# A change to a kernel

A Trainium2 kernel in raw Bass. Each change is traced through the code before it is run; then its result is given, and at the end why.

## The inputs

From the reference program:

~~~python
kernel_name = 'mk_hybrid_d1_jaxref_r8_591ad9'
~~~

The reference program's inputs, by name, type and shape:

~~~text
L0_attn_a_hidden_states: float32 [8, 512, 128]
L0_attn_a_ln_weight: float32 [128]
L0_attn_a_ln_bias: float32 [128]
L0_attn_a_k_weight: float32 [512, 128]
L0_attn_a_q_weight: float32 [512, 128]
L0_attn_a_bias: float32 [128]
L0_attn_b_w_qkv: float32 [384, 128]
L0_attn_b_w_out: float32 [128, 128]
L0_ffn_gate_w: float32 [128, 8]
L0_ffn_gate_b: float32 [8]
L0_ffn_w1: float32 [8, 128, 512]
L0_ffn_b1: float32 [8, 512]
L0_ffn_w2: float32 [8, 512, 128]
L0_ffn_b2: float32 [8, 128]
L0_ffn_ws1: float32 [128, 512]
L0_ffn_bs1: float32 [512]
L0_ffn_ws2: float32 [512, 128]
L0_ffn_bs2: float32 [128]
~~~

## The kernel

This version passes the check below. Parts that the changes do not touch are left out, as marked.

~~~python
from contextlib import ExitStack
import numpy as np
import concourse.bass as bass
from concourse import mybir
ALU = mybir.AluOpType
ACT = mybir.ActivationFunctionType
F32 = mybir.dt.float32
F16 = mybir.dt.float16
BF16 = mybir.dt.bfloat16
U32 = mybir.dt.uint32
I32 = mybir.dt.int32
AX = mybir.AxisListType
RMAX = bass.bass_isa.ReduceOp.max
P = 128
LN_EPS = 1e-5
HEADS, HEAD_DIM = 16, 8
E = 8
TPG = 4
GT = TPG * P
HB = 4
X_SCALE = 1024.0
ROW = 2 * P + 4
AT_DEST, AT_GATE = 2 * P, 2 * P + 2
HALF_PI = float(np.pi / 2)
CLIP = float(np.float32(1.0 - 1e-6))
ROOT_MAX = float(1.0 / np.sqrt(1.0 - CLIP * CLIP))
GUARD = float((1e-12 * np.pi ** 9) ** 2)
CHUNKS = 8
RS_TILES = 2
RU = RS_TILES * P
RING = 6
TERMS = ((0, 0), (0, 1), (0, 2), (1, 0), (1, 1), (2, 0))
def wait(engine, semaphore, value):
    if isinstance(value, int) and value <= 0:
        return
    engine.wait_ge(semaphore, value)
def settle(engine, passed):
    engine.sem_inc(passed, 1)
def steps(engine, count, unroll, parts, table=None):
    most = max(lag for lag, _ in parts)
    first = unroll * (1 + -(-max(0, most - 1) // unroll)) if unroll > 2 else 2 * -(-(most + 1) // 2)
    loops = max(0, (count - first) // unroll)
    def straight(s):
        for lag, part in parts:
            u = s - lag
            if 0 <= u < count:
                part(u, u // unroll, u % unroll, *(table(u, 1) if table else ()))
    if loops < 2:
        for s in range(count + most):
            straight(s)
        return
    for s in range(first):
        straight(s)
    with engine.Fori(0, loops) as i:
        known = {}
        for k in range(unroll):
            for lag, part in parts:
                c = (k - lag) % unroll
                h = i + (first + k - lag - c) // unroll
                if table and k - lag not in known:
                    known[k - lag] = table(i * unroll + (first + k - lag), 1)[0]
# ... lines 62 to 67 stand in the diff
            if 0 <= n - lag < count:
                part(n - lag)
LIN_ORDER = ((1, "state"), (2, "project"), (3, "gate_turn"), (0, "turn_x"), (1, "out"), (0, "kv"), (0, "q"),
             (3, "gate"), (1, "turn_out"))
LIN_RING = {"kv": "A", "out": "A", "turn_out": "A", "turn_x": "B", "state": "B", "gate_turn": "B",
            "q": "C", "project": "C", "gate": "C"}
FIRST_ORDER = ((6, "gate_turn"), (0, "value"), (6, "gate"))
FIRST_RING = {"gate_turn": "B", "value": "C", "gate": "C"}
# ... lines 76 to 82 left out
def first_turns(groups):
    t = Turns()
    for n in range(2 * groups + max(lag for lag, _ in FIRST_ORDER)):
        for lag, what in FIRST_ORDER:
            if 0 <= n - lag < 2 * groups and (n - lag) % 2:
                t.take(what, (n - lag) // 2, FIRST_RING[what])
    return t.turn
def lin_turns(groups):
    t = Turns()
    for n in range(groups + max(lag for lag, _ in LIN_ORDER)):
        for lag, what in LIN_ORDER:
            if 0 <= n - lag < groups:
                if (what, n - lag) == ("project", groups // 2 + 1):
                    for slot in range(2):
                        t.take("route", slot, "C")
                t.take(what, n - lag, LIN_RING[what])
    return t.turn
def by_units(count, parts):
    for n in range(2 * count + max(lag for lag, *_ in parts)):
        for lag, part, *whole in parts:
            if 0 <= n - lag < 2 * count and (whole or (n - lag) % 2):
                part(n - lag if whole else (n - lag) // 2)
def build(nc, x_in, ln_w, ln_b, k_w, q_w, a_bias, w_qkv, w_out, gate_w, gate_b,
          w1, b1, w2, b2, ws1, bs1, ws2, bs2, out):
    B, S, D = x_in.shape
    NG = B * S // GT
    NT = NG * TPG
    TOK = NT * P
    assert D == P and S == GT
    REGION = TOK + RU
    UNITS = (2 * TOK + E * (RU - 1)) // RU
    TABLE = -(-UNITS // 4) * 4
    SPARE = UNITS - 2 * TOK // RU
    HT = NT // 2
    PADS = E + SPARE
    NA = 2 * NG
    EARLY = 4
    FULL_UNITS = -(-(TOK - E * (RU - 1)) // RU)
    assert FULL_UNITS >= RING
    WE = (E + 1) * HB * P
    KB = len(TERMS) * (E + 1)
    routed = nc.dram_tensor("routed_rows", [E * REGION + SPARE * RU, ROW // 2], I32).ap()
    results = nc.dram_tensor("expert_results", [2 * TOK + PADS * RU, D], F32).ap()
    ctx = ExitStack()
    with ctx:
# ... lines 128 to 131 left out
        X = sb("X", [P, NT, D])
        big = sb("big", [P, NA * 1024])
# ... lines 134 to 158 left out
        ident, onesf = sb("ident", [P, P]), sb("onesf", [P, P])
        identh, identb = sb("identh", [P, P], F16), sb("identb", [P, P], BF16)
        onesb, before = sb("onesb", [P, P], BF16), sb("before", [P, P], BF16)
        mask = sb("mask", [P, D + HEADS])
        iota_e, region_of = sb("iota_e", [P, 1, E]), sb("region_of", [P, E])
        down_e = sb("down_e", [P, 1, E])
        chain_on = sb("chain_on", [P, E, NT // 2])
        unit_no = sb("unit_no", [P, TABLE])
# ... lines 167 to 188 left out
        XR = quarters.bitcast(F16).rearrange("p (t n) -> p t n", t=NT)
        XHL = carve([4 * TPG * ROW]).bitcast(F16).rearrange("p (r t c n) -> p r t c n", r=4, t=TPG, c=2)
# ... lines 191 to 196 left out
        UM = carve([2 * E, TABLE])
# ... lines 198 to 217 left out
        CN, CNI, NTI = sb("CN", [P, 2, E]), sb("CNI", [P, 2, E], I32), sb("NTI", [P, 2, E], I32)
        PADF, PADI = sb("PADF", [P, E]), sb("PADI", [P, E], I32)
        NTF, CUM, JUMP = sb("NTF", [P, 2, E]), sb("CUM", [P, 2 * E]), sb("JUMP", [P, 2 * E])
        LEN, jump_base = sb("LEN", [P, 2, E]), sb("jump_base", [P, 2 * E])
        UE, UR = sb("UE", [P, TABLE]), sb("UR", [P, TABLE])
        URI = sb("URI", [P, TABLE], I32)
        UW, UB = sb("UW", [P, TABLE], I32), sb("UB", [P, TABLE], I32)
# ... lines 225 to 232 left out
        TAIL = carve([RING * RS_TILES * (ROW - 2 * P) // 2]).bitcast(F16).rearrange("p (u r n) -> p u r n", u=RING,
                                                                                   r=RS_TILES)
        YT = RR[:].rearrange("p k n -> p (k n)")[:, 0:RING * RU].rearrange("p (u r d) -> p u r d", u=RING, r=RS_TILES)
        HH3 = HHF.rearrange("p r n -> p (r n)")[:, 0:3 * HB * RU].rearrange("p (u n) -> p u n", u=3)
        HL3 = HLF.rearrange("p r n -> p (r n)")[:, 0:3 * HB * RU].rearrange("p (u n) -> p u n", u=3)
        DG = sb("DG", [P, RING, RS_TILES, 2], U32)
        YG = RR
        assert carved[0] <= NA * 1024, carved[0]
# ... lines 241 to 243 left out
        assert carved[0] <= 9 * 1024, carved[0]
# ... lines 245 to 248 left out
        assert carved[0] <= routing_at, (carved[0], routing_at)
# ... lines 250 to 254 left out
        assert carved[0] <= NA * 1024, carved[0]
# ... lines 256 to 258 left out
        def up_out(k, b):
            if k % 3 == 2:
                return PBk[b // 2][:, b % 2 * RU:(b % 2 + 1) * RU]
            return PA[k % 3][:, b * RU:(b + 1) * RU]
        def down_out(k):
            return PC[k % 2][:, 0:RU]
# ... lines 265 to 268 left out
        USES = [("setup", (0, 0), (1, 1), (1, 0)),
                ("query", (0, 0), (per, per), (per, per)),
                ("score", (NA // 2, NA // 2), (0, 0), (0, 0)),
                ("first", (1, 1), (per, per), (2 * per, 2 * per))]
        for layer in range(2):
# ... lines 274 to 276 left out
            USES += [(f"shared{layer}", (NA // 2, NA // 2), (per, per), (per, per)),
# ... lines 278 to 291 left out
        for n in range(NG + 2):
            for lag, norm in ((0, 2), (2, 3)):
                if 0 <= n - lag < NG:
                    norm_turn[norm, n - lag] = len(norm_turn)
# ... lines 296 to 299 left out
        def turns(layer, k):
            return layer * (-(-(UNITS - k) // RING))
        def used(ring, part, slot):
            n = 0
            for name, *rings in USES:
                if name == part:
                    return n
                n += rings["ABC".index(ring)][slot]
            raise ValueError(part)
        def read(ring, part, slot, n):
            return used(ring, part, slot) + n + 1
        names = """x_first x_second kw_loaded small_loaded w1_loaded w2_loaded consts_made
# ... lines 312 to 317 left out
            xh_ready xl_ready xt_ready gate_ready route_step pm_ready counts_ready places_ready
            gap_ready th_ready routed_out_ready rows_ready
            cb_parts cbt_ready b2_loaded b2_steps scattered0 scattered1 scattered2 scattered3
            h1_ready hh_ready hl_ready y_ready y_copied y_turned
            table_step table_ready pads_made pads_stored
            xt_turned0 xt_turned1 xt_turned2 xt_turned3 xt_turned4 xt_turned5
            tail_loaded0 tail_loaded1 tail_loaded2 tail_loaded3 tail_loaded4 tail_loaded5
            rh_ready gelu_done rhh_ready rhl_ready ro_ready dst_ready out_done
            result_stored0 result_stored1 result_stored2 result_stored3 result_stored4 result_stored5
# ... lines 327 to 333 stand in the diff
        CONSTS, SCALE_STEPS, TABLE_STEPS, SMALL = 33, 10, 17, 10
        def roots(norm):
            return norm + 2
        xt_turned = [s[f"xt_turned{i}"] for i in range(RING)]
        tail_loaded = [s[f"tail_loaded{i}"] for i in range(RING)]
        yg_loaded = [s[f"yg_loaded{i}"] for i in range(4)]
        scattered = [s[f"scattered{i}"] for i in range(4)]
        result_stored = [s[f"result_stored{i}"] for i in range(RING)]
        def angles_done(engine, n, h, k):
            engine.wait_ge(a_read[k % 2], read("A", "score", k % 2, 2 * h + k // 2))
        def z_slot(n):
            at = (n + NA - CHUNKS + 1) % NA
# ... lines 346 to 351 left out
        def table_values(engine_type, table, stride):
            def values(u, n):
                _, found = nc.values_load_multi_w_load_instructions(
                    table[0:1, bass.ds(u, n)], [engine_type], min_val=0, max_val=(E - 1) * stride,
                    skip_runtime_bounds_check_because="the table's experts are clamped")
# ... lines 357 to 360 left out
        def _(sp):
            grouped = X[:].rearrange("p (g t) d -> p g t d", t=TPG)
            for half, name in enumerate(("x_first", "x_second")):
                mine = slice(half * NG // 2, (half + 1) * NG // 2)
                sp.dma_start(grouped[:, mine, :, :], x_view[:, mine, :, :]).then_inc(s[name], 16)
            sp.dma_start(KW[:], k_w.rearrange("(b p) d -> p b d", p=P)).then_inc(s["kw_loaded"], 16)
            small = [(LNW[:], ln_w.unsqueeze(1)), (LNB[:], ln_b.unsqueeze(1)),
# ... lines 368 to 373 left out
            for dst, src in small:
                sp.dma_start(dst, src).then_inc(s["small_loaded"], 16)
            assert len(small) == SMALL
            sp.dma_start(w1_stage[:, 0:E * HB * P].rearrange("p (e n) -> p e n", e=E),
                         w1.rearrange("e d n -> d e n")).then_inc(s["w1_loaded"], 16)
            sp.dma_start(w1_stage[:, E * HB * P:WE], ws1).then_inc(s["w1_loaded"], 16)
            sp.dma_start(w2_stage[:, 0:E * HB * P].rearrange("p (e h d) -> p e h d", e=E, h=HB),
                         w2.rearrange("e (h p) d -> p e h d", p=P)).then_inc(s["w2_loaded"], 16)
            sp.dma_start(w2_stage[:, E * HB * P:WE].rearrange("p (h d) -> p h d", h=HB),
                         ws2.rearrange("(h p) d -> p h d", p=P)).then_inc(s["w2_loaded"], 16)
            for i in range(len(TERMS)):
                at = i * (E + 1)
                sp.dma_start(B2A[at:at + E, :], b2).then_inc(s["b2_loaded"], 16)
                sp.dma_start(B2A[at + E:at + E + 1, :],
                             bs2.rearrange("(a d) -> a d", a=1)).then_inc(s["b2_loaded"], 16)
            for layer in range(2):
                def store_pad(row, n):
                    tiles = routed[bass.ds(row, RU), :].rearrange("(r p) n -> p r n", p=P)
                    zeros = pad_zeros[:].unsqueeze(1).to_broadcast([P, RS_TILES, P])
                    sp.dma_start(tiles[:, :, 0:P], zeros).then_inc(s["pads_stored"], 16)
                    sp.dma_start(tiles[:, :, P:ROW // 2], pad_tails[:, n, :, :]).then_inc(s["pads_stored"], 16)
                if layer == 0:
# ... lines 396 to 404 stand in the diff
                    sp.wait_ge(s["pads_stored"], 32 * (E * (layer + 1) + SPARE))
                    for k in range(4):
                        sp.wait_ge(scattered[k], 16 * 2 * TPG * (NG // 4) * (layer + 1))
                def load_rows(u, h, k):
                    wait(sp, s["rh_ready"], layer * UNITS + u - RING + 1)
                    wait(sp, s["dst_ready"], layer * UNITS + u - RING + 1)
                    row = sp.value_load(URI[0:1, bass.ds(u, 1)], min_val=0,
                                        max_val=E * REGION + (SPARE - 1) * RU)
                    unit = routed[bass.ds(row, RU), :].bitcast(F16)
                    sp.dma_start_transpose(XT2[:, k, :, :], unit[:, 0:2 * P]).then_inc(xt_turned[k], 16)
                    sp.dma_start(TAIL[:, k, :, :].bitcast(I32),
                                 routed[bass.ds(row, RU), P:ROW // 2].rearrange(
                                     "(r p) n -> p r n", p=P)).then_inc(tail_loaded[k], 16)
                    if isinstance(u, int) and u == RING - 1:
                        all_rows_stored()
                steps(sp, UNITS, RING, [(0, load_rows)])
                for k in range(RING):
                    sp.wait_ge(result_stored[k], 16 * RS_TILES * turns(layer + 1, k))
                def load_results(g, h, k):
                    wait(sp, s["x_moe"], layer * NG + g - 3)
                    sp.dma_start(YG[:, bass.ds(k, 1), :],
                                 results_view[:, bass.ds(g, 1), :]).then_inc(yg_loaded[k], 16)
                steps(sp, NG, 4, [(0, load_results)])
            def store(g, h, k):
                sp.wait_ge(s["x_moe"], NG + 1 + g)
                sp.dma_start(out_view[:, bass.ds(g, 1), :, :],
                             grouped[:, bass.ds(g, 1), :, :]).then_inc(s["stored"], 16)
            steps(sp, NG, 2, [(0, store)])
            sp.wait_ge(s["stored"], 16 * NG)
        @block.gpsimd
        def _(pool):
# ... lines 436 to 447 left out
            const(pool.memset(onesf[:], 1.0))
# ... lines 449 to 453 left out
            for view, inner in ((heads, [[0, HEAD_DIM]]), (mask[:, D:D + HEADS], [])):
                const(pool.affine_select(out=view, in_=view, compare_op=ALU.is_ge, fill=0.0, base=0,
                                         pattern=[[-HEAD_DIM, HEADS]] + inner, channel_multiplier=1))
                const(pool.affine_select(out=view, in_=view, compare_op=ALU.is_ge, fill=0.0,
# ... lines 458 to 461 left out
            const(pool.tensor_scalar(region_of[:], iota_e[:, 0, :], float(REGION), None, ALU.mult))
            const(pool.tensor_scalar(down_e[:, 0, :], iota_e[:, 0, :], -1.0, float(E), ALU.mult, ALU.add))
            const(pool.memset(jump_base[:], float(REGION)))
            const(pool.memset(jump_base[:, E - 1:E], float(REGION - E * REGION)))
            const(pool.memset(chain_on[:], 1.0))
            const(pool.memset(chain_on[:, :, 0:1], 0.0))
            const(pool.iota(iota_i[:], pattern=[[1, TABLE]], base=0, channel_multiplier=0))
            const(pool.tensor_copy(unit_no[:], iota_i[:]))
# ... lines 470 to 474 left out
            const(pool.affine_select(out=term_of[:], in_=term_of[:], compare_op=ALU.is_ge, fill=0.0, base=0,
                                     pattern=[[-(E + 1), len(TERMS)]], channel_multiplier=1))
            const(pool.affine_select(out=term_of[:], in_=term_of[:], compare_op=ALU.is_ge, fill=0.0, base=E,
                                     pattern=[[E + 1, len(TERMS)]], channel_multiplier=-1))
            for a, b in ((0, 3), (0, 5), (1, 4)):
                const(pool.tensor_tensor(out=term_of[:, a:a + 1], in0=term_of[:, a:a + 1],
                                         in1=term_of[:, b:b + 1], op=ALU.add))
            assert made[0] == CONSTS, made[0]
            def power(dst, src, n):
                return pool.tensor_tensor(out=dst, in0=src, in1=halfneg[:].to_broadcast([P, n]), op=ALU.pow)
# ... lines 485 to 491 left out
            pool.iota(pad_tails[:, :, :, 0:1], pattern=[[RU, PADS], [P, RS_TILES], [0, 1]], base=2 * TOK,
# ... lines 493 to 495 left out
            def add_bias(g, h, k):
                pool.wait_ge(s["xn_done"], g + 1)
                pool.tensor_tensor(out=X[:, bass.ds(g * TPG, TPG), :], in0=X[:, bass.ds(g * TPG, TPG), :],
                                   in1=ABIAS[:].unsqueeze(1).to_broadcast([P, TPG, D]),
                                   op=ALU.add).then_inc(s["bias_added"], 1)
            pool.wait_ge(s["small_loaded"], 16 * SMALL)
            steps(pool, NG, 2, [(0, add_bias)])
# ... lines 503 to 509 left out
                                   ALU.max).then_inc(s["rx_ready"], 1)
                pool.wait_ge(s["rx_ready"], g * 2 + 1)
                power(RX[:, slot, :], RX[:, slot, :], TPG).then_inc(s["rx_ready"], 1)
            def group_root(g, norm):
                pool.wait_ge(s["eps_added"], norm_turn[norm, g] + 1)
                power(RS[:, g * TPG:(g + 1) * TPG], VA[:, g * TPG:(g + 1) * TPG],
                      TPG).then_inc(s["root_made"], 1)
# ... lines 517 to 522 stand in the diff
                            pool.indirect_dma_start(
                                routed, bass.IndirectOffsetOnAxis(ap=SLQ[:, slot, t, c:c + 1], axis=0),
                                XHL[:, slot, t, c, :].bitcast(I32), None).then_inc(scattered[slot], 16)
                gates_done = ("gate_ready", (layer + 1) * NG)
                routing_done = ("routed_out_ready", 2 * (layer + 1))
                def summed(n):
                    return "y_ready", layer * NG + n
                behind = {2: gates_done, 3: routing_done, 4: summed(1), 5: summed(2), 6: summed(4), 7: summed(5)}
                def paced(g):
                    if g in behind:
                        signal, count = behind[g]
                        pool.wait_ge(s[signal], count)
# ... lines 535 to 564 left out
                def store_results(u, h, k):
# ... lines 566 to 568 left out
                    for r in range(RS_TILES):
                        pool.indirect_dma_start(
                            results, bass.IndirectOffsetOnAxis(ap=DG[:, k, r, 0:1], axis=0),
                            YT[:, k, r, :], None).then_inc(result_stored[k], 16)
                steps(pool, UNITS, RING, [(0, store_results)])
        @block.scalar
        def _(act):
# ... lines 576 to 607 left out
            def score_angles(n):
                if 0 <= n < NA:
# ... lines 610 to 616 left out
            for n in range(NA + 3):
# ... lines 618 to 627 left out
            def angle(n):
# ... lines 629 to 649 left out
            for n in (NA - 2, NA - 1):
                angles_done(act, n, n // 4, n % 4)
            for layer in range(2):
                def shared_gelu(n, h, k, early=False):
                    if isinstance(n, int) and n < EARLY and not early:
                        return
                    m = layer * NA + n
# ... lines 657 to 663 left out
                def lin_exp_kv(g):
# ... lines 665 to 671 left out
                    act.activation(VF[:, k, :, 0:D], kv[:, :, D:2 * D], ACT.Copy).then_inc(a_read[k], 1)
# ... lines 673 to 679 left out
                def lin_turn_out(g):
# ... lines 681 to 683 left out
                    act.activation(OT[k], PA[k][:, 0:GT], ACT.Copy).then_inc(a_read[k], 1)
                def shifted(rows, g):
                    for t in range(g * TPG, (g + 1) * TPG):
                        last = act.activation(rows[:, t - g * TPG, :], X[:, t, :], ACT.Identity,
                                              scale=RS[:, t:t + 1], bias=VB[:, t:t + 1])
                    return last
                def lin_normalise(g):
                    act.wait_ge(s["shift_made"], norm_turn[2, g] + 1)
                    wait(act, s["l_xt"], g - 1)
                    shifted(LXN[:, g % 2, :, :], g).then_inc(s["l_xn"], 1)
                def lin_turn_x(g):
# ... lines 695 to 697 left out
                    act.activation(LXT[:, k, :], PBk[k][:], ACT.Copy).then_inc(b_read[k], 1)
                def gate_normalise(g):
                    act.wait_ge(s["shift_made"], norm_turn[1 + 2 * layer, g] + 1)
                    wait(act, s["xl_ready"], layer * NG + g - 1)
                    shifted(XNG[:, g % 2, :, :], g).then_inc(s["g_xn"], 1)
                def gate_hi(g):
                    act.wait_ge(s["g_xn"], NG + g + 1)
                    act.activation(XR[:, g * TPG:(g + 1) * TPG, 0:D], XNG[:, g % 2, :, :], ACT.Copy,
                                   scale=X_SCALE).then_inc(s["xh_ready"], 1)
                def gate_turn(g):
                    k = g % 2
# ... lines 709 to 714 stand in the diff
                    act.activation(TH[:, tiles], DD[:, tiles], ACT.Tanh, scale=0.5).then_inc(s["th_ready"], 1)
                def first_gap(g):
                    if g == NG - 1:
                        gap(0)
                wait(act, s["hl_ready"], layer * NA)
                wait(act, s["rhl_ready"], layer * UNITS)
                wait(act, s["h1_ready"], layer * NA)
                wait(act, s["xl_ready"], layer * NG)
                wait(act, s["rows_ready"], layer * NG)
# ... lines 724 to 740 stand in the diff
                    g, slot = 2 * h + k // 2, k // 2
                    act.wait_ge(s["cbt_ready"], layer * NG + g + 1)
                    wait(act, s["y_ready"], layer * NG + g - 1)
                    act.activation(CT[:, slot, :, :].rearrange("p t c -> p (t c)"),
                                   PBk[slot][:].bitcast(BF16)[0:KB, 0:GT], ACT.Copy).then_inc(b_read[slot], 1)
                act.wait_ge(s["routed_out_ready"], 2 * (layer + 1))
                def copy_sums(n, h, k):
                    if k % 2 == 0:
                        return
                    g, slot = 2 * h + k // 2, k // 2
# ... lines 751 to 757 stand in the diff
                    wait(act, s["rhl_ready"], m - 2)
                    settle(act, s["act_passed"])
                    for b in range(HB):
                        ins = act.activation(HF[:, k % 3, b * RU:(b + 1) * RU], up_out(k, b),
                                             ACT.Gelu, scale=INV1, bias=B1T[:, bass.ds(b1_at + b, 1)])
                    ins.then_inc(s["gelu_done"], 1)
                act.wait_ge(s["table_ready"], layer + 1)
                act.wait_ge(s["hl_ready"], (layer + 1) * NA)
                steps(act, UNITS, RING, [(0, routed_gelu)],
                      table_values(mybir.EngineType.Activation, UB, HB))
        @block.tensor
        def _(pe):
# ... lines 770 to 786 left out
            def query_sum(g, h, k):
                pe.wait_ge(s["ysq_a"], g + 1)
                wait(pe, c_read[k], used("C", "query", k) + h)
                pe.matmul(PC[k][:], onesf[:], YSQ[:, k, :]).then_inc(s["norm_a"], 1)
# ... lines 791 to 800 left out
            for n in range(NA + 2):
# ... lines 802 to 818 left out
            for layer in range(2):
                def lin_turn_x(g):
                    k = g % 2
                    pe.wait_ge(s["l_xn"], g + 1)
# ... lines 823 to 871 left out
                def gate_rows_turn(g):
                    k = g % 2
                    pe.wait_ge(s["xl_ready"], layer * NG + g + 1)
                    wait(pe, b_read[k], (lin_free if layer else first_free)("gate_turn", g))
# ... lines 876 to 881 left out
                def gate_logits(g):
                    k = g % 2
                    pe.wait_ge(b_read[k], (lin_read if layer else first_read)("gate_turn", g))
# ... lines 885 to 932 left out
                def gate_turn(n, h, k):
# ... lines 934 to 972 left out
                def routed_up(u, h, k, w_at):
                    m = layer * UNITS + u
                    pe.wait_ge(xt_turned[k], 16 * (turns(layer, k) + h + 1))
# ... lines 976 to 984 left out
                def routed_down(u, h, k, w_at):
# ... lines 986 to 989 left out
                    for r in range(RS_TILES):
                        o = down_out(k)[:, r * D:(r + 1) * D]
                        for b in range(HB):
                            rows = slice(b * RU + r * P, b * RU + (r + 1) * P)
# ... lines 994 to 999 left out
                pe.wait_ge(s["table_ready"], layer + 1)
# ... lines 1001 to 1003 left out
        def _(dve):
            xg = lambda g: bass.ds(g * TPG, TPG)
# ... lines 1006 to 1016 left out
                def step(ins):
                    stat_steps[0] += 1
                    ins.then_inc(s["stat_step"], 1)
                    dve.wait_ge(s["stat_step"], stat_steps[0])
# ... lines 1021 to 1097 left out
            def scales():
# ... lines 1099 to 1118 left out
                dve.scalar_tensor_tensor(GS[:, 1, :], GWT[:], SG, GS[:, 0, :], ALU.mult,
                                         ALU.subtract).then_inc(s["gate_split"], 1)
            def weight_rest(c):
# ... lines 1122 to 1124 left out
                dve.scalar_tensor_tensor(lo[:, part_], stage[:, part_], scale_, hi[:, part_], ALU.mult,
                                         ALU.subtract).then_inc(s["w_split"], 1)
# ... lines 1127 to 1133 left out
            for n in range(NA + 4):
# ... lines 1135 to 1141 left out
                if n == 3:
                    dve.wait_ge(s["peak_made"], 2 * NG)
                    dve.tensor_reduce(amax[:, 0:2], peaks[:], AX.X, ALU.max).then_inc(s["amax_made"], 1)
# ... lines 1145 to 1155 left out
                def step(ins):
                    steps_[0] += 1
                    ins.then_inc(s["b2_steps"], 1)
                    dve.wait_ge(s["b2_steps"], steps_[0])
# ... lines 1160 to 1191 left out
            for layer in range(2):
                sp_ = f"shared{layer}"
                def combine(g, h, k, of=layer):
# ... lines 1195 to 1199 left out
                    dve.tensor_tensor(x, y[:, :, 0, :], x, ALU.add).then_inc(s["x_moe1"], 1)
                    dve.wait_ge(s["x_moe1"], n + 1)
                    dve.tensor_tensor(x, y[:, :, 1, :], x, ALU.add).then_inc(s["x_moe"], 1)
                def moments(g, norm):
# ... lines 1204 to 1208 left out
                    last.then_inc(s["aggr_done"], 1)
                    dve.wait_ge(s["aggr_done"], n + 1)
                    dve.tensor_scalar(VA[:, tiles], MV[:, tiles, 1], LN_EPS, None,
                                      ALU.add).then_inc(s["eps_added"], 1)
                def shift(g, norm):
                    n, tiles = norm_turn[norm, g], slice(g * TPG, (g + 1) * TPG)
                    dve.wait_ge(s["root_made"], n + 1)
                    dve.scalar_tensor_tensor(VB[:, tiles], MV[:, tiles, 0], -1.0, RS[:, tiles], ALU.mult,
                                             ALU.mult).then_inc(s["shift_made"], 1)
# ... lines 1218 to 1224 left out
                def lin_elu_k(g):
                    k = g % 2
                    dve.wait_ge(s["l_ke"], g + 1)
                    dve.scalar_tensor_tensor(KF[:, k, :, :].rearrange("p t d -> p (t d)"), KM[:, k, :],
                                             1.0, KP[:, k, :, :].rearrange("p t d -> p (t d)"), ALU.min,
                                             ALU.add).then_inc(s["l_kf"], 1)
                def lin_elu_q(g):
                    k = g % 2
                    dve.wait_ge(c_read[k], lin_read("q", g))
                    dve.scalar_tensor_tensor(QF[:, k, :], QM[:, k, :], 1.0, QP[:, k, :], ALU.min,
                                             ALU.add).then_inc(s["l_qf"], 1)
# ... lines 1236 to 1256 left out
                def lin_add(g):
                    k = g % 2
                    dve.wait_ge(s["l_fin"], g + 1)
                    dve.tensor_tensor(X[:, xg(g), :], PC[k][:].rearrange("p (t d) -> p t d", t=TPG),
                                      X[:, xg(g), :], ALU.add).then_inc(c_read[k], 1)
# ... lines 1262 to 1268 left out
                def gate_logits(g):
                    logits(g, g // 2, g % 2, "")
                    if g == NG // 2 - 1:
                        routing(0)
                        rows(0)
                    if NG // 2 <= g < NG - 1:
                        rows(g - NG // 2 + 1)
# ... lines 1276 to 1280 left out
                def first_hi(g):
                    dve.wait_ge(s["g_xn"], g + 1)
                    dve.tensor_scalar(XR[:, xg(g), 0:D], XNG[:, g % 2, :, :], X_SCALE, None,
                                      ALU.mult).then_inc(s["xh_ready"], 1)
                def lo_part(g, h, k, half):
                    n = layer * NG + g
                    dve.wait_ge(s["xh_ready"], n + 1)
                    dve.scalar_tensor_tensor(XR[:, xg(g), D:2 * D], XNG[:, k, :, :], X_SCALE,
                                             XR[:, xg(g), 0:D], ALU.mult,
                                             ALU.subtract).then_inc(s["xl_ready"], 1)
                def logits(g, h, k, half):
                    n = layer * NG + g
                    dve.wait_ge(s["gate_ready"], n + 1)
                    dve.scalar_tensor_tensor(
                        LG[:, xg(g), :], PC[k][:, 0:TPG * E].rearrange("p (t e) -> p t e", t=TPG), INVG,
                        GB[:].unsqueeze(1).to_broadcast([P, TPG, E]), ALU.mult, ALU.add).then_inc(c_read[k], 1)
                def routing(half):
# ... lines 1298 to 1301 left out
                    def step(*several):
                        n[0] += 1
                        several[-1].then_inc(s["route_step"], 1)
                        dve.wait_ge(s["route_step"], n[0])
                    def each(a, c):
                        return a[:, mine, c:c + 1].to_broadcast([P, HT, E])
# ... lines 1308 to 1310 left out
                    down = down_e[:].to_broadcast([P, HT, E])
                    lg = LG[:, mine, :]
                    step(dve.tensor_reduce(MX[:, mine, 0], lg, AX.X, ALU.max))
                    step(dve.tensor_tensor(OH[:, 0, :, :], lg, each(MX, 0), ALU.is_equal))
                    step(dve.tensor_tensor(OH[:, 0, :, :], OH[:, 0, :, :], down, ALU.mult))
                    step(dve.tensor_reduce(IXF[:, mine, 0], OH[:, 0, :, :], AX.X, ALU.max))
                    step(dve.tensor_tensor(OH[:, 0, :, :], down, each(IXF, 0), ALU.is_equal))
                    step(dve.scalar_tensor_tensor(lg, OH[:, 0, :, :], -3e38, lg, ALU.mult, ALU.add))
                    step(dve.tensor_reduce(MX[:, mine, 1], lg, AX.X, ALU.max))
                    dve.tensor_tensor(DD[:, mine], MX[:, mine, 0], MX[:, mine, 1],
                                      ALU.subtract).then_inc(s["gap_ready"], 1)
                    step(dve.tensor_tensor(OH[:, 1, :, :], lg, each(MX, 1), ALU.is_equal))
                    step(dve.tensor_tensor(OH[:, 1, :, :], OH[:, 1, :, :], down, ALU.mult))
                    step(dve.tensor_reduce(IXF[:, mine, 1], OH[:, 1, :, :], AX.X, ALU.max))
                    step(dve.tensor_tensor(OH[:, 1, :, :], down, each(IXF, 1), ALU.is_equal))
                    dve.tensor_tensor(PM[:, mine, :], OH[:, 0, :, :], OH[:, 1, :, :], ALU.add).then_inc(s["pm_ready"], 1)
                    dve.wait_ge(s["th_ready"], done)
                    step(*[dve.tensor_scalar(GW[:, mine, c], TH[:, mine], 0.5 - c, 0.5, ALU.mult, ALU.add)
# ... lines 1329 to 1331 left out
                    step(dve.tensor_tensor(CB[:, mine, 0:E], CB2[:, 0, :, :], CB2[:, 1, :, :], ALU.add))
                    dve.wait_ge(s["counts_ready"], done)
                    counts, counts_read, counts_free = route_bank(layer, half, 0)
                    places, places_read, places_free = route_bank(layer, half, 1)
                    tiles = counts[:, 0:HT * E].rearrange("p (t e) -> p e t", t=HT)
                    step(dve.tensor_copy(D1[:, :, 0], PADF[:] if half else region_of[:]),
                         dve.tensor_copy(D1[:, :, 1:HT], tiles[:, :, 0:HT - 1]))
                    step(dve.tensor_tensor_scan(EX.rearrange("p e t -> p (e t)"),
                                                chain_on[:].rearrange("p e t -> p (e t)"),
                                                D1[:].rearrange("p e t -> p (e t)"), 0.0, ALU.mult, ALU.add))
                    dve.tensor_tensor(PADF[:], EX[:, :, HT - 1], tiles[:, :, HT - 1],
                                      ALU.add).then_inc(counts_read, 1)
                    dve.wait_ge(s["places_ready"], done)
                    dve.tensor_tensor(PLACE, places[:, 0:HT * E].rearrange("p (t e) -> p t e", t=HT),
                                      EX.rearrange("p e t -> p t e"), ALU.add).then_inc(places_read, 1)
                    dve.wait_ge(counts_read, counts_free + 1)
                    dve.wait_ge(places_read, places_free + 1)
                    if half == 0:
                        dve.tensor_tensor(CN[0:1, 0, :], PADF[0:1], region_of[0:1], ALU.subtract)
                    step(*[dve.tensor_tensor(SLT[:, c, :, :], PLACE, OH[:, c, :, :], ALU.mult)
                           for c in range(2)])
                    for c in range(2):
                        ins = dve.tensor_reduce(SLF[:, mine, c], SLT[:, c, :, :], AX.X, ALU.add)
                    ins.then_inc(s["routed_out_ready"], 1)
                    assert n[0] == done * ROUTE_STEPS, n[0]
                    dve.wait_ge(s["routed_out_ready"], done)
                def rows(g):
# ... lines 1359 to 1366 stand in the diff
                                    GW[:, xg(g), :].unsqueeze(3))
                    dve.tensor_copy(SLQ[:, slot, :, :], SLF[:, xg(g), :]).then_inc(s["rows_ready"], 1)
                def gate_parts(half):
                    done = [(2 * layer + half) * GATE_STEPS]
                    mine = slice(half * HT, (half + 1) * HT)
                    def step(ins):
                        done[0] += 1
                        ins.then_inc(s["cb_parts"], 1)
                        dve.wait_ge(s["cb_parts"], done[0])
# ... lines 1376 to 1378 left out
                    def times(a, n):
                        return a.unsqueeze(2).to_broadcast([P, HT, n, E + 1])
# ... lines 1381 to 1383 left out
                    step(dve.tensor_tensor(CBR[:], CB[:, mine, :], CB6[:, mine, 0:E + 1], ALU.subtract))
                    step(dve.tensor_copy(block(3, 2), times(CBR[:], 2)))
                    step(dve.tensor_tensor(CBR[:], CBR[:], CB6[:, mine, 3 * (E + 1):4 * (E + 1)], ALU.subtract))
                    step(dve.tensor_copy(CB6[:, mine, 5 * (E + 1):KB], CBR[:]))
                    assert done[0] == (2 * layer + half + 1) * GATE_STEPS
                def shared_split(n, h, k):
                    m, slot = layer * NA + n, k // 2
# ... lines 1391 to 1397 left out
                    dve.scalar_tensor_tensor(HL[:, slot, b, :], hf, SH, HH[:, slot, b, :], ALU.mult,
                                             ALU.subtract).then_inc(s["hl_ready"], 1)
                def shared_add(n, h, k):
                    if k % 2 == 0:
                        return
                    g, slot = 2 * h + k // 2, k // 2
# ... lines 1404 to 1448 stand in the diff
                rows_at = {1: 5, 3: 6, 6: 7}
                def later_gates(n, h, k):
# ... lines 1451 to 1458 stand in the diff
                else:
                    by_units(NG, [(6, first_hi), (0, third, 1), (6, gate_lo), (4, first_shift), (8, gate_logits),
                                  (1, ninth, 1), (3, first_add)])
                routing(1)
# ... lines 1463 to 1469 stand in the diff
                    dve.tensor_copy(DG[:, k, :, :].rearrange("p r n -> p (r n)"),
                                    TAIL[:, k, :, :].bitcast(U32).rearrange("p r n -> p (r n)")).then_inc(
                                        s["dst_ready"], 1)
                def routed_split(u, h, k):
                    m = layer * UNITS + u
                    dve.wait_ge(s["gelu_done"], m + 1)
                    wait(dve, s["ro_ready"], m - 2)
                    dve.tensor_scalar(HH3[:, k % 3, :], HF[:, k % 3, 0:HB * RU], SH, None,
                                      ALU.mult).then_inc(s["rhh_ready"], 1)
                    dve.wait_ge(s["rhh_ready"], m + 1)
                    dve.scalar_tensor_tensor(HL3[:, k % 3, :], HF[:, k % 3, 0:HB * RU], SH, HH3[:, k % 3, :],
                                             ALU.mult, ALU.subtract).then_inc(s["rhl_ready"], 1)
                def routed_out(u, h, k):
# ... lines 1483 to 1485 left out
                    wait(dve, result_stored[k], 16 * RS_TILES * (turns(layer, k) + h))
                    settle(dve, s["dve_passed"])
                    dve.scalar_tensor_tensor(YT[:, k, :, :],
                                             down_out(k).rearrange("p (r d) -> p r d", r=RS_TILES), INV2,
                                             DG[:, k, :, 1:2].bitcast(F32).to_broadcast([P, RS_TILES, D]),
                                             ALU.mult, ALU.mult).then_inc(s["out_done"], 1)
                steps(dve, UNITS, RING, [(1, routed_dest), (1, routed_split), (3, routed_out)])
                if layer:
                    steps(dve, NG, 4, [(0, combine)])
# ... lines 1495 to 1513 left out
~~~

## The check

Each version is built for the chip and then run in the instruction-level simulator with its race detector on. The run must end, and the outputs must be finite and agree with the reference within bounds. A version can fail by a data race, a semaphore race, a deadlock, NaN or inf, wrong values, a read of memory that it has not written, or a refusal by the build. The simulator fills memory that was never written with NaN and refuses most reads of bytes that still belong to an earlier tile. The race detector takes semaphore waits and drains, with what follows from them, as order. Queue order serves between TensorE's matmuls and transposes, except in the row-tile case below; on another engine it does not order a compute instruction's write after an earlier compute instruction's read, whatever the distance. It also counts as data races, when nothing orders them, two engines on one PSUM bank and 32-partition quadrant, reads included; two matmuls from different row tiles of one tiling mode into one bank and quadrant; and two Pool instructions in which different Q7 cores both read or both write the same 16 partitions, the cores being counted from each operand's start partition. A wait on an engine's compute instruction covers its earlier compute instructions. Most reads of SBUF or PSUM bytes last written under another tensor's name are refused, padding included.

## Change 1, to the kernel above

~~~diff
--- before.py
+++ after.py
@@ -62,6 +62,12 @@
                 part(h * unroll + c, h, c, *([known[k - lag]] if table else ()))
     for s in range(first + loops * unroll, count + most):
         straight(s)
+def unrolled(count, slots, parts):
+    for n in range(count + max(lag for lag, _ in parts)):
+        for lag, part in parts:
+            u = n - lag
+            if 0 <= u < count:
+                part(u, u // slots, u % slots)
 def straight(count, parts):
     for n in range(count + max(lag for lag, _ in parts)):
         for lag, part in parts:
@@ -327,7 +333,7 @@
             yg_loaded0 yg_loaded1 yg_loaded2 yg_loaded3 x_moe1 x_moe
             l_xt l_q_ready l_kv_ready l_qe l_ke l_qf l_kf l_vf
             l_state l_kvm l_out l_nrm l_rnr l_ot l_fin ones_made stored
-            aggr_done eps_added root_made shift_made l_xn g_xn""".split()
+            aggr_done eps_added root_made shift_made l_xn g_xn rows_copied""".split()
         s = {n: sem(n) for n in names}
         ROUTE_STEPS = 17
         GATE_STEPS = 5
@@ -396,9 +402,10 @@
                     sp.wait_ge(s["pads_made"], 3)
                     for t in range(SPARE):
                         store_pad(E * REGION + t * RU, E + t)
-                sp.wait_ge(s["table_ready"], layer + 1)
+                sp.wait_ge(s["table_step"], layer * TABLE_STEPS + 1)
                 for e in range(E):
                     store_pad(sp.value_load(PADI[0:1, e:e + 1], min_val=0, max_val=E * REGION - RU), e)
+                sp.wait_ge(s["table_ready"], layer + 1)
                 for k in range(4):
                     sp.wait_ge(scattered[k], 16 * 2 * TPG * (NG // 4 * layer + 1))
                 def all_rows_stored():
@@ -517,6 +524,7 @@
             for layer in range(2):
                 def scatter(g, h, slot, tiles=range(TPG)):
                     pool.wait_ge(s["rows_ready"], layer * NG + g + 1)
+                    pool.wait_ge(s["rows_copied"], layer * NG + g + 1)
                     settle(pool, s["pool_passed"])
                     for t in tiles:
                         for c in range(2):
@@ -709,6 +717,16 @@
                     act.wait_ge(s["xt_ready"], layer * NG + g + 1)
                     act.activation(XT[:, g, :, :].rearrange("p c t -> p (c t)"), PBk[k][:].bitcast(F16),
                                    ACT.Copy).then_inc(b_read[k], 1)
+                def copy_rows(g):
+                    slot = g % 4
+                    act.wait_ge(s["xl_ready"], layer * NG + g + 1)
+                    wait(act, scattered[slot], 16 * 2 * TPG * (layer * (NG // 4) + g // 4))
+                    act.activation(XHL[:, slot, :, :, 0:2 * P],
+                                   XR[:, g * TPG:(g + 1) * TPG, :].unsqueeze(2).to_broadcast([P, TPG, 2, 2 * P]),
+                                   ACT.Copy).then_inc(s["rows_copied"], 1)
+                def copy_first(g):
+                    if g <= NG // 2:
+                        copy_rows(g)
                 def gap(half):
                     act.wait_ge(s["gap_ready"], 2 * layer + half + 1)
                     tiles = slice(half * HT, (half + 1) * HT)
@@ -724,17 +742,18 @@
                 if layer:
                     straight(NG, [(1, lin_exp_kv), (3, gate_normalise), (2, lin_turn_out), (3, gate_hi),
                                   (1, lin_exp_q), (0, first_gap), (0, lin_normalise), (0, lin_turn_x),
-                                  (3, gate_turn)])
+                                  (3, gate_turn), (6, copy_first)])
                 else:
                     def first_normalise(g):
                         gate_normalise(g)
                         if g == NG // 2 + 1:
                             gap(0)
                     by_units(NG, [(1, angle_square, 1), (4, value_squares), (9, gate_turn), (2, sixth, 1),
-                                  (0, angle, 1), (6, first_normalise)])
+                                  (0, angle, 1), (6, first_normalise), (16, copy_first)])
                 gap(1)
                 for n in range(EARLY):
                     shared_gelu(n, 0, n, early=True)
+                copy_rows(5)
                 def turn_gates(n, h, k):
                     if k % 2:
                         return
@@ -751,7 +770,11 @@
                     act.wait_ge(s["y_ready"], layer * NG + g + 1)
                     wait(act, s["y_turned"], layer * NG + g - 1)
                     act.activation(YS[:, slot, :], PC[slot][:], ACT.Identity, scale=INV2).then_inc(s["y_copied"], 1)
-                steps(act, NA, 4, [(0, shared_gelu), (1, turn_gates), (2, copy_sums)])
+                copies_at = {5: 6, 8: 7}
+                def later_copies(n, h, k):
+                    if isinstance(n, int) and n in copies_at:
+                        copy_rows(copies_at[n])
+                unrolled(NA, 4, [(0, shared_gelu), (1, turn_gates), (2, copy_sums), (0, later_copies)])
                 def routed_gelu(u, h, k, b1_at):
                     m = layer * UNITS + u
                     act.wait_ge(s["rh_ready"], m + 1)
@@ -1359,8 +1382,6 @@
                     slot = g % 4
                     wait(dve, scattered[slot], 16 * 2 * TPG * (layer * (NG // 4) + g // 4))
                     settle(dve, s["dve_passed"])
-                    dve.tensor_copy(XHL[:, slot, :, :, 0:2 * P], XR[:, xg(g), :].unsqueeze(2).to_broadcast(
-                        [P, TPG, 2, 2 * P]))
                     dve.tensor_copy(XHL[:, slot, :, :, AT_DEST:AT_GATE].bitcast(I32),
                                     dest[:, xg(g), :].unsqueeze(3))
                     dve.tensor_copy(XHL[:, slot, :, :, AT_GATE:ROW].bitcast(F32),
@@ -1404,45 +1425,49 @@
                     dve.wait_ge(s["y_turned"], layer * NG + g + 1)
                     dve.tensor_tensor(X[:, xg(g), :], PC[slot][:].rearrange("p (t d) -> p t d", t=TPG),
                                       X[:, xg(g), :], ALU.add).then_inc(c_read[slot], 1)
-                def table():
-                    n = [layer * TABLE_STEPS]
+                table_done = [layer * TABLE_STEPS]
+                def table(part):
+                    n = table_done
                     def step(*several):
                         n[0] += 1
                         several[-1].then_inc(s["table_step"], 1)
                         dve.wait_ge(s["table_step"], n[0])
                     one = slice(0, 1)
-                    step(dve.scalar_tensor_tensor(CN[one, 1, :], PADF[one], float(RU - 1), region_of[one], ALU.add,
-                                                  ALU.subtract))
-                    step(dve.tensor_copy(CNI[one], CN[one]))
-                    step(dve.tensor_scalar(NTI[one], CNI[one], RU.bit_length() - 1, None, ALU.logical_shift_right))
-                    step(dve.tensor_copy(NTF[one], NTI[one]))
+                    begun, by_unit = UM[one], UM[one].rearrange("p e u -> p u e")
                     whole, most = NTF[one, 0, :], NTF[one, 1, :]
-                    if layer:
-                        dve.wait_ge(s["pads_stored"], 32 * (E * layer + SPARE))
-                        for k in range(RING):
-                            dve.wait_ge(result_stored[k], 16 * RS_TILES * turns(layer, k))
-                    step(dve.tensor_copy(PADI[one], PADF[one]))
-                    step(dve.tensor_copy(LEN[one, 0, :], whole),
-                         dve.tensor_tensor(LEN[one, 1, :], most, whole, ALU.subtract))
-                    step(dve.tensor_tensor_scan(CUM[one], onesf[one, 0:2 * E], LEN[one].rearrange("p a e -> p (a e)"),
-                                                0.0, ALU.mult, ALU.add))
-                    step(dve.scalar_tensor_tensor(JUMP[one], NTF[one].rearrange("p a e -> p (a e)"), float(-RU),
-                                                  jump_base[one], ALU.mult, ALU.add))
-                    after = JUMP[one, E - 1:2 * E - 1]
-                    step(dve.scalar_tensor_tensor(after, whole, float(RU), after, ALU.mult, ALU.add))
-                    begun, by_unit = UM[one], UM[one].rearrange("p e u -> p u e")
-                    step(dve.tensor_tensor(begun, unit_no[one].unsqueeze(1).to_broadcast([1, 2 * E, TABLE]),
-                                           CUM[one].unsqueeze(2).to_broadcast([1, 2 * E, TABLE]), ALU.is_ge))
-                    step(dve.tensor_reduce(UE[one], by_unit, AX.X, ALU.add))
-                    step(dve.scalar_tensor_tensor(UE[one], UM[one, E - 1, :], float(-E), UE[one], ALU.mult, ALU.add))
-                    step(dve.tensor_tensor(begun, begun, JUMP[one].unsqueeze(2).to_broadcast([1, 2 * E, TABLE]),
-                                           ALU.mult))
-                    step(dve.tensor_reduce(UR[one], by_unit, AX.X, ALU.add))
-                    step(dve.scalar_tensor_tensor(UR[one], unit_no[one], float(RU), UR[one], ALU.mult, ALU.add))
-                    step(dve.tensor_scalar(UW[one], UE[one], float(E - 1), float(HB * P), ALU.min, ALU.mult))
-                    step(dve.tensor_scalar(UB[one], UE[one], float(E - 1), float(HB), ALU.min, ALU.mult))
-                    assert n[0] == (layer + 1) * TABLE_STEPS
-                    dve.tensor_copy(URI[one], UR[one]).then_inc(s["table_ready"], 1)
+                    if part == "counts":
+                        if layer:
+                            dve.wait_ge(s["pads_stored"], 32 * (E * layer + SPARE))
+                            for k in range(RING):
+                                dve.wait_ge(result_stored[k], 16 * RS_TILES * turns(layer, k))
+                        step(dve.tensor_copy(PADI[one], PADF[one]))
+                        step(dve.scalar_tensor_tensor(CN[one, 1, :], PADF[one], float(RU - 1), region_of[one], ALU.add,
+                                                      ALU.subtract))
+                        step(dve.tensor_copy(CNI[one], CN[one]))
+                        step(dve.tensor_scalar(NTI[one], CNI[one], RU.bit_length() - 1, None, ALU.logical_shift_right))
+                        step(dve.tensor_copy(NTF[one], NTI[one]))
+                        step(dve.tensor_copy(LEN[one, 0, :], whole),
+                             dve.tensor_tensor(LEN[one, 1, :], most, whole, ALU.subtract))
+                        step(dve.tensor_tensor_scan(CUM[one], onesf[one, 0:2 * E], LEN[one].rearrange("p a e -> p (a e)"),
+                                                    0.0, ALU.mult, ALU.add))
+                        step(dve.scalar_tensor_tensor(JUMP[one], NTF[one].rearrange("p a e -> p (a e)"), float(-RU),
+                                                      jump_base[one], ALU.mult, ALU.add))
+                        after = JUMP[one, E - 1:2 * E - 1]
+                        step(dve.scalar_tensor_tensor(after, whole, float(RU), after, ALU.mult, ALU.add))
+                    if part == "experts":
+                        step(dve.tensor_tensor(begun, unit_no[one].unsqueeze(1).to_broadcast([1, 2 * E, TABLE]),
+                                               CUM[one].unsqueeze(2).to_broadcast([1, 2 * E, TABLE]), ALU.is_ge))
+                        step(dve.tensor_reduce(UE[one], by_unit, AX.X, ALU.add))
+                        step(dve.scalar_tensor_tensor(UE[one], UM[one, E - 1, :], float(-E), UE[one], ALU.mult, ALU.add))
+                    if part == "rows":
+                        step(dve.tensor_tensor(begun, begun, JUMP[one].unsqueeze(2).to_broadcast([1, 2 * E, TABLE]),
+                                               ALU.mult))
+                        step(dve.tensor_reduce(UR[one], by_unit, AX.X, ALU.add))
+                        step(dve.scalar_tensor_tensor(UR[one], unit_no[one], float(RU), UR[one], ALU.mult, ALU.add))
+                        step(dve.tensor_scalar(UW[one], UE[one], float(E - 1), float(HB * P), ALU.min, ALU.mult))
+                        step(dve.tensor_scalar(UB[one], UE[one], float(E - 1), float(HB), ALU.min, ALU.mult))
+                        assert n[0] == (layer + 1) * TABLE_STEPS
+                        dve.tensor_copy(URI[one], UR[one]).then_inc(s["table_ready"], 1)
                 def later_rows(n, h, k):
                     if isinstance(n, int) and n in rows_at:
                         rows(rows_at[n])
@@ -1451,8 +1476,9 @@
                     if isinstance(n, int) and n == 4:
                         gate_parts(1)
                 def later_table(n, h, k):
-                    if isinstance(n, int) and n == 7:
-                        table()
+                    if isinstance(n, int) and n in table_at:
+                        table(table_at[n])
+                table_at = {7: "counts", 9: "experts", 10: "rows"}
                 if layer:
                     straight(NG, [(0, lin_combine), (1, lin_elu_k), (4, gate_logits), (0, lin_shift), (3, gate_lo),
                                   (1, lin_mask), (1, lin_elu_q), (2, lin_add), (1, lin_divide), (2, gate_shift)])
@@ -1463,7 +1489,7 @@
                 rows(4)
                 gate_parts(0)
                 wait(dve, s["rhl_ready"], layer * UNITS)
-                steps(dve, NA, 4, [(4, shared_add), (0, later_rows), (0, shared_split), (0, later_gates), (0, later_table)])
+                unrolled(NA, 4, [(4, shared_add), (0, later_rows), (0, shared_split), (0, later_gates), (0, later_table)])
                 def routed_dest(u, h, k):
                     dve.wait_ge(tail_loaded[k], 16 * (turns(layer, k) + h + 1))
                     wait(dve, result_stored[k], 16 * RS_TILES * (turns(layer, k) + h))
~~~

### Trace

1. Hunks in order.
- `unrolled`: a Python loop that calls `part(u, u // slots, u % slots)`.
- New semaphore `rows_copied`.
- SP: pads now start at `table_step >= layer*17+1`; `table_ready` is waited after the pads.
- Pool `scatter`: extra wait on `rows_copied`.
- Scalar: `copy_rows` and `copy_first`. They read XR and write `XHL[..., 0:2P]`, with lag 16 (layer 0) and lag 6 (layer 1). `copy_rows(5)` comes before the shared loop, and 6 and 7 come at n = 5 and 8.
- Scalar and Vector shared loops: `steps` becomes `unrolled`.
- Vector `rows`: the wide copy is removed.
- Vector `table`: split into "counts" (n=7), "experts" (n=9) and "rows" (n=10), with PADI first.

2. Sizes. `rows_at` reaches group 7 and `rows(4)` comes first, so NG=8, NA=16, NT=32, TOK=4096. The old `steps(…,16,4)` had first=8 and loops=2, so the middle was a `Fori`. Unrolled, u takes every value 0..15 with h=u//4, k=u%4: the same arguments as the straight part. `isinstance(n, int)` is now always true. `shared_gelu` skips n<4 only, and those run early. n=9, 10 (table) and n=8 (copy) would have fallen inside the old Fori, so the unrolling is needed.

3. Operand legality of `copy_rows`. Source XR, fp16 in SBUF, broadcast to [P,4,2,256]; destination [P,4,2,256], fp16. Partition plus three free dims, the same shapes as the removed copy. Fp16 through fp32 Copy is exact. Values hold.

4. Is XR complete at the read? The wait is `xl_ready >= layer*NG+g+1`. `lo_part` increments it after `wait_ge(xh_ready, n+1)`, so the high half (Vector in layer 0, Scalar in layer 1) is also finished. Closed.

5. Order of `rows_copied` increments. Layer 0 uses `by_units` with lag 16: group g at n=2g+17, so 0..4 at 17,19,21,23,25. Then 5, then 6 at loop n=5, 7 at n=8. Layer 1 does the same, with 0..4 at n=6..10. Counts 1..8, then 9..16. Scatter waits `layer*NG+g+1` for both producers. Both halves of each row are covered; the two engines write disjoint columns, 0:256 and 256:260.

6. XHL reuse. `copy_rows(4)` in layer 0 waits `scattered[0] >= 16*2*4*1 = 128`: group 0's eight DMAs at full count. Group 0 of layer 1 waits 256, all of layer 0's. No later increment of that slot can start until the copy is done, so no count can be filled early.

7. Who protects XR from being overwritten in layer 1, now that Scalar reads it? `wait(act, rows_ready, layer*NG)` does not cover all of Scalar's copies. But `gate_hi` waits `g_xn >= NG+g+1`, incremented by a Scalar compute instruction after layer 0's copies, and a wait on an engine's compute instruction covers its earlier compute ones. Vector's `lo_part` waits `xh_ready` from that `gate_hi`. Both halves are ordered by semaphores and not by queue order.

8. XHL is carved from `big`, where layer 0's angles lived; does Scalar write it too early? At n=17 the order is angle_square, value_squares(6), gate_turn, sixth(15), angle, first_normalise(5), which calls `gap(0)`, then copy_first(0). `gap(0)` waits `gap_ready >= 1`, incremented in Vector's `routing(0)` within gate_logits(3), the call that then runs `rows(0)`. So the Scalar write is behind Vector's earlier work there. Carve offsets are left out; the remaining difference is the PE counts/places waits later in routing. The Scalar engine has its own n=17 work on value unit 6 behind it. No printed line shows an overlap.

9. Layer 1: copy_first(0) at n=6 precedes Vector's `rows(0)` (n=7). It waits xl_ready 9, which follows Vector's combines. Those follow SP's waits on every `result_stored`, so routed buffers of layer 0 are finished. Linear buffers live through n=9 already overlapped with XHL's old writes at n=7, so they cannot share those bytes.

10. Deadlock at the first trips. Layer 0: scatter(0) needs rows(0) (after `th_ready` from gap(0)) and copy 0, just after gap(0) in the same n. Copy 1 (n=19) is behind normalise(6); Vector's gate_logits(4) at n=17 is already behind first_shift(6), so no new root dependence. Copy 2 at n=21 follows normalise(7), while rows(2) at n=19 already follows shift(7). Layer 1: copy 1 at n=7 needs gate_shift(4), Vector n=6; rows(1) is at Vector n=8. Copy 3 at n=9 needs gate_shift(6), Vector n=8; rows(3) is at n=10. In these trips copies never demand later Vector work than rows do.

11. Deadlock in the shared loop. `copy_rows(5)` waits for scatter(1), not paced. Copy 6 waits for scatter(2), paced on gate_ready. Copy 7 waits for scatter(3), paced on `routed_out_ready`; that needs `th_ready` from `gap(1)`, earlier on Scalar. Scatter(4) waits summed(1), but copy 7 does not need scatter(4). Pool's lines 535 to 564 are left out. No cycle in the printed lines.

12. Does Scalar's late XR read now escape `table_ready`, which used to follow `rows(7)`? Copy 7 sits after gelu(8). Vector n=9 runs shared_split(9) before the n=10 table part; it consumes gelu(9), later on Scalar. Its exact wait is left out, but the SP loads also sit behind rows that scatter must finish before `all_rows_stored`. The first six units target XT2 and TAIL, and no printed line places them on XR.

13. Table count: counts 9 (PADI, CN, CNI, NTI, NTF, LEN, CUM, JUMP, after), experts 3, rows 5: 17 = TABLE_STEPS. `table_done` persists as a list. `begun`, `by_unit`, `whole`, `most` are rebuilt per call; `after` is used only in "counts". UM lives from n=9 to n=10 across shared work: only `rows(…)` and `gate_parts` are moved-in neighbours, and they ended at n=6 and 4. In-place `begun` follows the waited UE steps.

14. PADI early. SP waits step 1 (layer 0: 1; layer 1: 18). Vector writes PADI in layer 1 only after `pads_stored >= 32*(E+SPARE)` and all `result_stored`, so layer 0's reads are finished before new pads land. Pad rows begin at PADF, beyond the scattered rows. Later `table_step` increments only raise the count, and the wait is monotone. `pads_made` is still waited first.

15. First units before all scatters: LEN puts `whole` (half 0 counts over 256) first; FULL_UNITS = ceil((4096-2040)/256) = 9 ≥ 6. SP still waits scatters of groups 0..3 after `table_ready`. Unchanged in effect.

16. Weighing. The riskiest new access is Scalar's write of XHL over `big` in layer 0, closed by `act.wait_ge(s["gap_ready"], ...)` ahead of it; the XR rewrite in layer 1 is closed by the `g_xn` wait. Hidden carve offsets and Pool order leave some doubt. The forecast is a pass.

Verdict before the run: it passes the check (chance of passing: 83 in 100).

### Result

The version passed the check.

## Why change 1 passed

A near version deadlocked:

~~~text
DeadlockException: Deadlock detected!
simulate(): machine quiescent with 14 timeline(s) still parked — deadlock:
  The program has branches, so an instruction said to be still to come may never run.
  Core 0: PE is stuck at I-5119 (TensorLoad, kernel.py:354): table_ready (Sem178) is 0 and must be >= 1. Nothing found on this core adds to it.
  Core 0: ACT is stuck at I-2758 (EventSemaphore, just before kernel.py:354): table_ready (Sem178) is 0 and must be >= 1. Nothing found on this core adds to it.
  Core 0: SP is stuck at I-252 (EventSemaphore, just bef
~~~

From that version to this one:

~~~diff
--- before.py
+++ after.py
@@ -63,4 +63,10 @@
     for s in range(first + loops * unroll, count + most):
         straight(s)
+def unrolled(count, slots, parts):
+    for n in range(count + max(lag for lag, _ in parts)):
+        for lag, part in parts:
+            u = n - lag
+            if 0 <= u < count:
+                part(u, u // slots, u % slots)
 def straight(count, parts):
     for n in range(count + max(lag for lag, _ in parts)):
@@ -769,5 +775,5 @@
                     if isinstance(n, int) and n in copies_at:
                         copy_rows(copies_at[n])
-                steps(act, NA, 4, [(0, shared_gelu), (1, turn_gates), (2, copy_sums), (0, later_copies)])
+                unrolled(NA, 4, [(0, shared_gelu), (1, turn_gates), (2, copy_sums), (0, later_copies)])
                 def routed_gelu(u, h, k, b1_at):
                     m = layer * UNITS + u
@@ -1484,5 +1490,5 @@
                 gate_parts(0)
                 wait(dve, s["rhl_ready"], layer * UNITS)
-                steps(dve, NA, 4, [(4, shared_add), (0, later_rows), (0, shared_split), (0, later_gates), (0, later_table)])
+                unrolled(NA, 4, [(4, shared_add), (0, later_rows), (0, shared_split), (0, later_gates), (0, later_table)])
                 def routed_dest(u, h, k):
                     dve.wait_ge(tail_loaded[k], 16 * (turns(layer, k) + h + 1))
~~~

The easiest place to break was the shared loop. Under `steps(..., NA, 4, ...)` with NA = 16, both Vector (largest lag 4) and Scalar (largest lag 2) get `first` = 8 and `loops` = 2. Iterations 8 to 15 are then traced once inside `engine.Fori`, and `u` is no Python integer there. `table_at` places "experts" at 9 and "rows" at 10, each guarded by `isinstance(n, int)`, so both are silently dropped. The only `.then_inc(s["table_ready"], 1)` sits in "rows".

The near version's message fits this: PE and ACT wait for `table_ready`, which "is 0 and must be >= 1. Nothing found on this core adds to it". Its three differing hunks only define and use `unrolled`. Scalar's `copies_at` entry 8 would vanish in the same way. `rows_copied` would then stop one short and group 7's scatter would wait (not run on its own).

`unrolled` calls `part(u, u // slots, u % slots)` with plain integers 0 to 15, so every keyed piece is emitted. The deciding rule comes from the code of `steps`. Other risks are held by `act.wait_ge(s["xl_ready"], ...)`, the `scattered[slot]` wait before `copy_rows` writes, Pool's wait on `rows_copied`, and SP's `table_step` wait before it reads `PADI`.

On a chip. No chip run of this version is shown, and a pass in the simulator leaves that open.

The trace in hindsight. The forecast was right. Step 2 decided it: it found first = 8 and loops = 2, and placed n = 8, 9 and 10 in the old Fori.

Step 8 is false in "at n=17 the order is angle_square, value_squares(6), gate_turn, sixth(15), angle": the whole parts stop at index 15, so angle_square (16) and angle (17) are not called, and gate_turn has n − lag = 8, which is even. Only value_squares(6), sixth(15), first_normalise(5) and copy_first(0) run. Its conclusion about `gap(0)` stands.

Steps 8, 9 and 12 rested partly on left-out carve offsets or waits, and step 11 on left-out Pool lines. The pass settles these for the simulator only.

To carry over. When work is keyed to fixed iteration numbers behind `isinstance(n, int)`, compute which iterations the loop helper emits as Python integers and which fall in its runtime loop, and check that every key, above all the one with the final semaphore increment, is really emitted.
